# A change to a kernel

A Trainium2 kernel in Tile. Each change is traced through the code before it is run; then its result is given, and at the end why.

## The inputs

From the reference program:

~~~python
kernel_name = 'mk_hybrid_d1_jaxref_r4_5c62de'
~~~

The reference program's inputs, by name, type and shape:

~~~text
L0_attn_a_x: float32 [4, 512, 512]
L0_attn_a_gamma: float32 [512]
L0_attn_a_beta: float32 [512]
L0_attn_a_W1: float32 [128, 512]
L0_attn_a_b1: float32 [128]
L0_attn_a_W2: float32 [64, 128]
L0_attn_a_b2: float32 [64]
L0_attn_a_W3: float32 [1, 64]
L0_attn_a_b3: float32 [1]
L0_attn_a_Wqkv: float32 [192, 512]
L0_attn_a_bqkv: float32 [192]
L0_attn_a_Wout: float32 [512, 64]
L0_attn_a_bout: float32 [512]
L0_attn_b_W_attn: float32 [512, 1536]
L0_attn_b_W_proj: float32 [512, 512]
L0_attn_b_lambda_q1: float32 [512]
L0_attn_b_lambda_k1: float32 [512]
L0_attn_b_lambda_q2: float32 [512]
L0_attn_b_lambda_k2: float32 [512]
L0_ffn_w_gate_up: float32 [4096, 512]
L0_ffn_w_down: float32 [512, 2048]
~~~

## The kernel

This version passes the check below. Parts that the changes do not touch are left out, as marked.

~~~python
import heapq
from contextlib import ExitStack
import numpy as np
import concourse.bass as bass
import concourse.tile as tile
from concourse import mybir
from concourse._compat import with_exitstack
from concourse.masks import make_identity
F32 = mybir.dt.float32
F16 = mybir.dt.float16
I32 = mybir.dt.int32
U32 = mybir.dt.uint32
AF = mybir.ActivationFunctionType
ALU = mybir.AluOpType
AX = mybir.AxisListType
PSUM = bass.MemoryType.PSUM
DRAM = bass.MemoryType.DRAM
B, S, D = 4, 512, 512
NT = S // 128
KK = D // 128
INTER = 2048
NC = INTER // 128
TOPK = 51
ROUNDS = (TOPK + 7) // 8
GROUPS = (13, 13, 13, 12)
PAUSE = 1.0
EPS = 1e-5
R_BUFS = 8
LEAD = 6
SX = 2.0 ** 10
PK_G, PK_B, PK_B1, PK_B2, PK_W3, PK_B3, PK_M1, PK_M2, PK_N = 0, 4, 8, 9, 10, 11, 12, 13, 14
def _size(dt):
    return 2 if dt == F16 else 4
class Plan:
    STICK = 8.0
    DRAIN = 0.1
    PERIOD = 3.41333
    LAG = {"PE": 0.2, "ACT": 0.135, "DVE": 0.12, "POOL": 0.06, "SP": 0.1}
    class Engine:
        def __init__(self, plan, key, eng):
            self.plan, self.key, self.eng = plan, key, eng
        def __getattr__(self, op):
            return lambda *a, **k: self.plan.add(self.key, self.eng, op, a, k)
    def __init__(self, nc):
        self.tasks, self.tiles, self.tags = [], {}, {}
        self.behind = ((), 0.0)
        self.pause = {}
        E = mybir.EngineType
        self.kinds = {"PE": E.PE, "ACT": E.Activation, "DVE": E.DVE, "POOL": E.Pool, "SP": E.SP}
        engs = (("PE", nc.tensor), ("ACT", nc.scalar), ("DVE", nc.vector), ("POOL", nc.gpsimd), ("SP", nc.sync))
        self.engines = [self.Engine(self, k, e) for k, e in engs]
    @staticmethod
    def free(ap):
        n = 1
        for d in list(ap.shape)[1:]:
            n *= d
        return n
    def cost(self, key, op, a, k):
        free = self.free
        if key == "PE":
            n, m = free(a[0]), free(a[1])
            f32 = a[1].dtype == F32
            if op == "transpose":
                return n / 1200 + 0.0025, 128, 0
            w = 32 if m <= 32 else 64 if m <= 64 else 128
            t = (n / 1200 + 0.0027) * 2 if f32 else n / 2400 + 0.0027
            if w < 128:
                t += 0.024 if f32 else 0.012
            return t, w, (a[0].start_partition() or 0) // w if w < 128 else 0
        if key == "SP":
            return 0.48, 0, 0
        aps = [x for x in a if hasattr(x, "tensor")]
        n = max(free(x) for x in aps)
        ptrs = sum(free(x) == 1 for x in list(a[1:]) + list(k.values()) if hasattr(x, "tensor"))
        psum = any(x.space == PSUM for x in aps)
        if key == "ACT":
            if op == "copy":
                t = 0.04 if psum else 0.08 + (0.29 if n > 600 else 0)
            elif "accum_out" in k:
# ... lines 80 to 83 left out
        elif key == "DVE":
            fast = op in ("tensor_scalar", "tensor_copy") and not psum
            if op == "reciprocal":
                t = 0.055 + n * 0.0064
# ... lines 88 to 104 left out
    def span(ap):
        item = _size(ap.dtype)
        dims = list(ap.ap)
        lo = ap.offset
        if ap.space == DRAM:
            return 0, 1, lo * item, (lo + sum(s * (n - 1) for s, n in dims) + 1) * item
        p0 = ap.start_partition()
        lo -= p0 * dims[0][0] if lo >= dims[0][0] and dims[0][0] else 0
        return p0, p0 + ap.shape[0], lo * item, (lo + sum(s * (n - 1) for s, n in dims[1:]) + 1) * item
    def add(self, key, eng, op, a, k):
        i = len(self.tasks)
        deps, tiles = set(), []
        outs = [a[0]] + ([k["accum_out"]] if "accum_out" in k else [])
        ins = [x for x in list(a[1:]) + [v for n, v in k.items() if n != "accum_out"]]
        ins = [x.ap if isinstance(x, bass.IndirectOffsetOnAxis) else x for x in ins]
        for write, group in ((False, ins), (True, outs)):
            for x in group:
                if not hasattr(x, "tensor"):
                    continue
                name = x.tensor.name
                t = self.tiles.get(name)
                if t is None:
                    tag = getattr(x.tensor, "cap_key", None)
                    if tag is not None:
                        bufs = x.tensor.bufs or x.tensor.tag_meta.bufs
                        self.tags.setdefault(tag, [bufs, []])[1].append(name)
                    t = self.tiles[name] = {"tag": tag, "hist": [], "tasks": set()}
                tiles.append(name)
                r = self.span(x)
                keep = []
                for h in t["hist"]:
                    (p0, p1, b0, b1), j, w = h
                    hit = p0 < r[1] and r[0] < p1 and b0 < r[3] and r[2] < b1
                    if hit and (w or write):
                        if j != i:
                            deps.add(j)
                        if write and r[0] <= p0 and p1 <= r[1] and r[2] <= b0 and b1 <= r[3]:
                            continue
                    keep.append(h)
                keep.append((r, i, write))
                t["hist"] = keep
                t["tasks"].add(i)
        for j in self.behind[0]:
            deps.add(j)
            self.pause[j, i] = self.behind[1]
        self.behind = ((), 0.0)
        cost, width, col = self.cost(key, op, a, k)
        self.tasks.append((key, eng, op, a, k, deps, set(tiles), cost, width, col))
    def run(self, rank, edges, pre, tags, back=False, stick=0.0):
        tasks = self.tasks
        n = len(tasks)
        tags = {k: (b, list(reversed(t))) for k, (b, t) in tags.items()}
        left = {m: len(t["tasks"]) for m, t in self.tiles.items()}
        tagged = {m: t["tag"] for m, t in self.tiles.items()}
        waits = [pre[i] + sum(tagged[m] is not None for m in t[6]) for i, t in enumerate(tasks)]
        ready = [0.0] * n
        start = [0.0] * n
# ... lines 162 to 173 left out
        P = self.PERIOD
        def settle(i, t):
            if t > ready[i]:
                ready[i] = t
            waits[i] -= 1
            if not waits[i]:
                heapq.heappush(soon[tasks[i][0]], (ready[i], i))
        def place(tag, t):
            if tags[tag][1]:
                for j in self.tiles[tags[tag][1].pop()]["tasks"]:
                    settle(j, t)
        for tag, (bufs, _) in tags.items():
# ... lines 186 to 241 left out
    def issue(self, tc, rounds=5):
        tasks = self.tasks
        n = len(tasks)
        after, before = [[] for _ in range(n)], [[] for _ in range(n)]
        npre, nsuc = [0] * n, [0] * n
        self.xfer = [0.0] * n
        for i, t in enumerate(tasks):
            if t[2] == "dma_start":
                self.xfer[i] = self.free(t[3][0]) * t[3][0].shape[0] * _size(t[3][0].dtype) / 300e3
        for j, t in enumerate(tasks):
            for i in t[5]:
                k, kj = tasks[i][0], t[0]
                lag = 0.0 if k == kj == "PE" else self.LAG[k] + (0.05 if kj in ("PE", "POOL") else 0.0)
                if tasks[i][2] == "indirect_dma_start":
                    lag = 1.5
                lag = self.pause.get((i, j), lag)
                after[i].append((j, lag))
                before[j].append((i, lag + (1.6 + self.xfer[i] if self.xfer[i] else 0.0)))
                npre[j] += 1
                nsuc[i] += 1
        rank, t = [], 0.0
        for task in tasks:
            rank.append(t)
            if task[0] == "PE":
                t += task[7] * task[8] / 128
        best = None
        for r in range(rounds + 1):
            key = {m: min(rank[i] for i in t["tasks"]) for m, t in self.tiles.items()}
            tags = {k: (b, sorted(ms, key=key.get) if r else ms) for k, (b, ms) in self.tags.items()}
            order, start, length = self.run(rank, after, npre, tags, stick=self.STICK)
            if best is None or length < best[0]:
                best = (length, order)
            if r == rounds:
                break
            end = [start[i] + tasks[i][7] for i in range(n)]
            key = {m: max(end[i] for i in t["tasks"]) for m, t in self.tiles.items()}
            tags = {k: (b, sorted(ms, key=key.get, reverse=True)) for k, (b, ms) in self.tags.items()}
            _, bs, _ = self.run([-e for e in end], before, nsuc, tags, True)
            rank = [-(bs[i] + tasks[i][7]) for i in range(n)]
        order = best[1]
        with tc.manual_schedule(engines=set(self.kinds.values())):
            for i in order:
                _, eng, op, a, k = tasks[i][:5]
                getattr(eng, op)(*a, **k)
@with_exitstack
def hybrid_block(ctx: ExitStack, tc: tile.TileContext, I, out):
    nc = tc.nc
    plan = Plan(nc)
    T, A, V, P, SP = plan.engines
    ps = ctx.enter_context(tc.tile_pool(name="ps", bufs=3, space=PSUM))
    dram = ctx.enter_context(tc.tile_pool(name="dram", bufs=1, space=DRAM))
    cpool = ctx.enter_context(tc.tile_pool(name="const", bufs=1))
    pp = ctx.enter_context(tc.tile_pool(name="pairs", bufs=2))
    fp = ctx.enter_context(tc.tile_pool(name="ffn", bufs=2))
    def const(name, shape, dt=F32, pool=None):
        return (pool or cpool).tile(shape, dt, name=name, tag=name)
    def zt(name):
        return ps.tile([128, 512], F32, name=name, tag="z", bufs=7)
    def pzt(name):
        return ps.tile([128, 512], F32, name=name, tag="z", bufs=7)
    def simt(name):
        return ps.tile([128, 512], F32, name=name, tag="sim", bufs=1)
    def acct(name):
        return ps.tile([128, 512], F32, name=name, tag="z", bufs=7)
    def wtmp(name):
        return fp.tile([128, 512], F32, name=name, tag="pt", bufs=5)
    def mm(o, l, r, st, sp):
        T.matmul(o, l, r, start=st, stop=sp)
    ident = const("ident", [128, 128])
# ... lines 311 to 324 left out
    xa_d = [dram.tile([128, NT, D], F32, name=f"xa{b}", tag=f"xa{b}") for b in range(B)]
    kv_d = [dram.tile([S, 128], F32, name=f"kv{b}", tag=f"kv{b}") for b in range(B)]
    wf_d = [dram.tile([128, 2, 1536], F16, name=f"wf{c}", tag=f"wf{c}") for c in range(NC)]
    wx_d = [dram.tile([128, 2, 2, 512], F16, name=f"wx{c}", tag=f"wx{c}") for c in range(8)]
# ... lines 329 to 331 left out
    s_gu, s_d, s_a, s_p, s_w = (sc[:, i : i + 1] for i in range(5))
    c_tanh, c_down, c_exp, c_proj, c_kv, w_up, w_dn, c_nexp = (sc[:, i : i + 1] for i in range(5, 13))
    w2s = const("w2s", [128, 2, 64], F16)
    def top(dst, src, n):
        w = fp.tile([128, 4, 128], F32, name="diag", tag="ft", bufs=2)
        z = zt("top")
        for i in range(n):
            V.tensor_scalar(w[:, i, :], ident, src[:, i : i + 1], None, ALU.mult)
        mm(z[:, 0 : n * 128], ones, w[:, 0:n, :], True, True)
        V.tensor_reduce(dst, z[:, 0 : n * 128].rearrange("p (a n) -> p a n", n=128), AX.X, ALU.max)
    def pow2(dst, src, n):
        top(dst, src, n)
        d = dst.bitcast(I32)
        V.tensor_scalar(dst, dst, 1e-36, None, ALU.max)
        V.tensor_scalar(d, d, 0x7F800000, 1, ALU.bitwise_and, ALU.logical_shift_right)
        V.tensor_scalar(d, d, 127 << 22, None, ALU.add)
        V.tensor_scalar(d, d, 0x7F800000, None, ALU.bitwise_and)
    def rsqrt(y, x, u):
        yi = y.bitcast(I32)
        V.tensor_scalar(yi, x.bitcast(I32), 1, None, ALU.logical_shift_right)
        V.tensor_scalar(yi, yi, -1, 0x5F3759DF, ALU.mult, ALU.add)
        for _ in range(4):
            V.tensor_tensor(u, y, y, ALU.mult)
            V.scalar_tensor_tensor(u, u, -0.5, x, ALU.mult, ALU.mult)
            V.scalar_tensor_tensor(y, u, 1.5, y, ALU.add, ALU.mult)
    def prep_w2():
        b1 = pk[:, PK_B1 : PK_B1 + 1]
        V.scalar_tensor_tensor(ab1, b1, -1.0, b1, ALU.mult, ALU.max)
        j2 = fp.tile([128, 64], F32, name="j2", tag="ft", bufs=2)
        n1 = const("n1", [128, 1], pool=fp)
        A.activation(j2, w2t, AF.Square, accum_out=n1)
        pow2(pw[:, 4:5], n1, 1)
        V.reciprocal(ipw[:, 4:5], pw[:, 4:5])
        V.tensor_scalar(s_w, ipw[:, 4:5], 2.0 ** 12, None, ALU.mult)
        V.tensor_scalar(w_up, ipw[:, 4:5], 2.0 ** 26, None, ALU.mult)
        V.tensor_scalar(w_dn, pw[:, 4:5], 2.0 ** -26, None, ALU.mult)
        wn = fp.tile([128, 64], F32, name="w2n", tag="ft", bufs=2)
        V.tensor_scalar(wn, w2t, s_w, -1.0, ALU.mult, ALU.mult)
        V.tensor_copy(w2s[:, 0, :], wn)
        V.tensor_tensor(w2s[:, 1, :], wn, w2s[:, 0, :], ALU.subtract)
    def prep_scales():
        n2 = const("n2", [128, 68], pool=fp)
        loads = [I["wgu"][t * 128 : (t + 1) * 128] for t in range(32)]
# ... lines 375 to 383 left out
        nm = const("nm4", [128, 4], pool=fp)
# ... lines 385 to 396 left out
    def prep_lambda():
        yield 0
        dt_ = fp.tile([128, 2], F32, name="ldot", tag="ldot", bufs=1)
# ... lines 400 to 406 left out
        ev = fp.tile([128, 2], F32, name="lexp", tag="lexp", bufs=1)
        P.tensor_tensor(ev, ebase, dt_, ALU.pow)
        lm = fp.tile([128, 4], F32, name="lmv", tag="lmv", bufs=1)
# ... lines 410 to 422 left out
    def split(name, hi, lo, src, s):
        w = fp.tile([128, 512], F32, name=name, tag="pt", bufs=5)
        SP.dma_start(w, src)
        A.activation(hi, w, AF.Copy, scale=s)
        V.scalar_tensor_tensor(lo, w, s, hi, ALU.mult, ALU.subtract)
    def layernorm(name, src, dst, tiles):
        n, t0 = len(tiles), tiles[0]
        st = fp.tile([128, n, 6], F32, name=name + "st", tag="lnst", bufs=2)
        mv = fp.tile([128, n, 2], F32, name=name + "mv", tag="lnmv", bufs=2)
        rs = fp.tile([128, 4, n], F32, name=name + "rs", tag="lnrs", bufs=2)
        for i, t in enumerate(tiles):
            V.bn_stats(st[:, i, :], src[:, t, :])
        for i in range(n):
            V.bn_aggr(mv[:, i, :], st[:, i, :])
        V.tensor_scalar(rs[:, 0, :], mv[:, :, 1], EPS, SX ** -2.0, ALU.add, ALU.mult)
        rsqrt(rs[:, 1, :], rs[:, 0, :], rs[:, 3, :])
        V.scalar_tensor_tensor(rs[:, 2, :], mv[:, :, 0], -1.0, rs[:, 1, :], ALU.mult, ALU.mult)
        for i, t in enumerate(tiles):
            A.activation(dst[:, t, :], src[:, t, :], AF.Identity, scale=rs[:, 1, i : i + 1], bias=rs[:, 2, i : i + 1])
    st_a = {}
    def phase_a(b):
# ... lines 444 to 456 left out
        st = fp.tile([128, NT, 6], F32, name=f"ln0_{b}st", tag="lnst", bufs=2)
        mv = fp.tile([128, NT, 2], F32, name=f"ln0_{b}mv", tag="lnmv", bufs=2)
        rs = fp.tile([128, 8, NT], F32, name=f"ln0_{b}rs", tag="lnrs", bufs=2)
        n = 2 if b == 0 else NT
        for t0 in range(0, NT, n):
# ... lines 462 to 484 left out
        for k in range(KK):
# ... lines 486 to 488 left out
            gk, bk = pk[:, PK_G + k : PK_G + k + 1], pk[:, PK_B + k : PK_B + k + 1]
            if b == 0 and k % 2:
                V.tensor_scalar(xn[:, k, :], tp, gk, bk, ALU.mult, ALU.add)
            else:
                A.activation(xn[:, k, :], tp, AF.Identity, scale=gk, bias=bk)
            yield 1
        hp = zt(f"hp{b}")
        for k in range(KK):
            mm(hp, w1t[:, k, :], xn[:, k, :], k == 0, k == KK - 1)
        m1 = pp.tile([128, 8], F32, name=f"hm{b}", tag="hm", bufs=3)
        V.tensor_reduce(m1[:, 0:1], hp, AX.X, ALU.max, apply_absolute_value=True)
        V.tensor_tensor(m1[:, 0:1], m1[:, 0:1], ab1, ALU.add)
        top(m1[:, 1:2], m1[:, 0:1], 1)
# ... lines 502 to 507 left out
        V.tensor_scalar(m1[:, 6:7], m1[:, 3:4], pk[:, PK_B1 : PK_B1 + 1], None, ALU.mult)
        tr = bigt(f"ht{b}")
        tr, hc = tr[:, 0:2], tr[:, 2:4]
        A.activation(hc[:, 0, :], hp, AF.Copy, scale=m1[:, 3:4])
        A.activation(hc[:, 1, :], hp, AF.Identity, scale=m1[:, 3:4], bias=m1[:, 6:7])
        V.tensor_scalar(tr.bitcast(I32), hc.bitcast(I32), -8192, None, ALU.bitwise_and)
        hw = pp.tile([128, 2, S], F32, name=f"hw{b}", tag="hw", bufs=2)
        hv = hw.bitcast(F16).rearrange("p a (n t) -> p a n t", t=2)
        A.copy(hv[:, :, :, 1], tr)
        V.tensor_tensor(hv[:, :, :, 0], hc, tr, ALU.subtract)
        yield 4
        zp = zt(f"zp{b}")
        av = hw[:, 1, :].bitcast(F16).rearrange("p (g s k t) -> p g s k t", s=2, k=16, t=2)
        for n, (w, t) in enumerate(((0, 0), (1, 1), (0, 1))):
            for s in range(2):
                mm(zp[64 * s : 64 * s + 64, 0:256], w2s[:, w, :], av[:, :, s, :, t], n == 0, n == 2)
        zb = pp.tile([128, 256], F32, name=f"zb{b}", tag="zb", bufs=2)
        V.tensor_scalar(zb, zp[:, 0:256], -1.0, m1[:, 4:5], ALU.mult, ALU.add)
        w3 = pp.tile([128, 47], F32, name=f"w3{b}", tag="w3", bufs=3)
# ... lines 527 to 529 left out
        q = pp.tile([128, NT, 64], F32, name=f"q{b}", tag="q", bufs=3)
        kv = fp.tile([128, NT, 128], F32, name=f"kvs{b}", tag="pt", bufs=5)
        for t in range(NT):
            qp = zt(f"qp{b}_{t}")
            for k in range(KK):
                mm(qp[:, 0:192], xn[:, k, t * 128 : (t + 1) * 128], wqkv[:, k, :], k == 0, k == KK - 1)
            V.tensor_tensor(q[:, t, :], qp[:, 0:64], bqkv[:, 0:64], ALU.add)
            V.tensor_tensor(kv[:, t, :], qp[:, 64:192], bqkv[:, 64:192], ALU.add)
            yield 1
        SP.dma_start(kv_d[b].rearrange("(t p) e -> p t e", p=128), kv)
        st_a[b] = (hw, zb, w3, q)
    sims = {}
    row = [0]
    gathered = []
    topks = []
    def pair_group(b, it, k, g):
        hw, zb, _, _ = st_a[b]
        i1 = it * 128 + g * 32 + k
        m = pp.tile([128, 2, S], F32, name=f"m{b}_{i1}", tag="m", bufs=4)
        z = acct(f"z{b}_{i1}") if b == 0 and g % 2 else pzt(f"z{b}_{i1}")
        r = pp.tile([128, S], F32, name=f"r{b}_{i1}", tag="r", bufs=R_BUFS)
        V.tensor_scalar(m[:, 0, :], hw[:, 0, :], hw[:, 1, i1 : i1 + 1], None, ALU.min)
        V.tensor_scalar(m[:, 1, :], hw[:, 0, :], hw[:, 1, i1 + 16 : i1 + 17], None, ALU.min)
        mv = m.bitcast(F16).rearrange("p a (n t) -> p a n t", t=2)
        for n, (w, t) in enumerate(((0, 0), (1, 1), (0, 1))):
            for s in range(2):
                mm(z[64 * s : 64 * s + 64, :], w2s[:, w, :], mv[:, s, :, t], n == 0, n == 2)
        c = it * 64 + g * 16 + k
        A.activation(r, z, AF.Relu, bias=zb[:, c : c + 1])
        return r
    sims_open = {}
    def pair_sums(b, it, k, rr):
        w3 = st_a[b][2]
        if k == 0:
            sims_open[0] = simt(f"sim{b}_{it}")
        sim = sims_open[0]
        for g in range(4):
            mm(sim[32 * g : 32 * g + 32, :], w3[:, 15 - k : 47 - k], rr[g], k == 0, k == 15)
        if k < 15:
            return
        s = pp.tile([128, S], F32, name=f"sims{b}_{it}", tag="sims", bufs=2)
        A.activation(s, sim, AF.Identity, bias=pk[:, PK_B3 : PK_B3 + 1])
        dg = s[:, it * 128 : (it + 1) * 128]
        P.affine_select(dg, dg, [[-1, 128]], ALU.not_equal, 0.0, base=0, channel_multiplier=1)
        sims[b, it] = s
        topks.append([topk_tile(b, it), row[0], b])
    aos = {}
    def topk_tile(b, it):
        s = sims.pop((b, it))
        ix = pp.tile([128, 8 * ROUNDS], U32, name=f"ix{b}_{it}", tag="ix")
        idx = pp.tile([128, 4 * ROUNDS], U32, name=f"idx{b}_{it}", tag="idx", bufs=1)
        vm = pp.tile([128, 8 * ROUNDS], F32, name=f"vm{b}_{it}", tag="vm")
        q = st_a[b][3][:, it, :]
        sc_ = pp.tile([128, TOPK, 32], F32, name=f"sc{b}_{it}", tag="sc", bufs=1)
        gs = []
        for r in range(ROUNDS):
            sl = slice(8 * r, 8 * r + 8)
            V.max(vm[:, sl], s)
            plan.behind = (tuple(gathered), PAUSE)
            V.max_index(ix[:, sl], vm[:, sl], s)
            if r + 1 < ROUNDS:
                V.match_replace(s, vm[:, sl], s, -3.0e38)
            done = 0
            for part in range(2):
                cols = range(8 * r + 4 * part, min(8 * r + 4 * part + 4, TOPK))
                if not cols:
                    continue
                if part:
                    plan.behind = (tuple(gathered), PAUSE)
                    V.tensor_copy(idx[:, 4 * r : 4 * r + 4], ix[:, cols[0] : cols[0] + 4])
                for col in cols:
                    if not gs or j == GROUPS[len(gs) - 1]:
                        g, j = pp.tile([128, 13, 128], F32, name=f"g{b}_{it}_{len(gs)}", tag="g", bufs=5), 0
                        gs.append((g, col, GROUPS[len(gs)]))
                    at = idx[:, col - 4 * r - 4 : col - 4 * r - 3] if part else ix[:, col : col + 1]
                    P.indirect_dma_start(g[:, j, :], None, kv_d[b], bass.IndirectOffsetOnAxis(ap=at, axis=0))
                    j += 1
                    done += j == GROUPS[len(gs) - 1]
                gathered[:] = range(len(plan.tasks) - len(cols), len(plan.tasks))
            yield 2
            if done:
                w, lo, n = gs[-1 if j == GROUPS[len(gs) - 1] else -2]
                V.tensor_tensor(w[:, :n, 0:64], w[:, :n, 0:64], q.unsqueeze(1).to_broadcast([128, n, 64]), ALU.mult)
                V.tensor_tensor(sc_[:, lo : lo + n, :], w[:, :n, 0:32], w[:, :n, 32:64], ALU.add)
        mx = pp.tile([128, 2, 32], F32, name=f"mx{b}_{it}", tag="mx")
        c = float(1.0 / np.sqrt(2.0))
        def over(dst, scr, parts, op):
            cur, n = parts[0], parts[0].shape[1]
            for p in parts[1:]:
                k = p.shape[1]
                V.tensor_tensor(scr[:, 0:k], cur[:, 0:k], p, op)
                cur = scr
            while n > 2:
                k = n // 2
                V.tensor_tensor(scr[:, 0:k], scr[:, 0:k], scr[:, n - k : n], op)
                n -= k
            V.tensor_tensor(dst, scr[:, 0], scr[:, 1], op)
        scr = gs[0][0][:, :, 0:32]
        parts = [sc_[:, lo : lo + n, :] for _, lo, n in gs]
        over(mx[:, 0, :], scr, parts, ALU.max)
        V.tensor_tensor(sc_, sc_, mx[:, 0, :].unsqueeze(1).to_broadcast([128, TOPK, 32]), ALU.subtract)
        A.activation(sc_, sc_, AF.Exp, scale=c)
        over(mx[:, 1, :], scr, parts, ALU.add)
        yield 8
# ... lines 634 to 641 left out
        ao = pp.tile([128, 64], F32, name=f"ao{b}_{it}", tag="ao", bufs=8)
        pvs = [g[:, :n, 64:128] for g, _, n in gs]
        over(ao, pvs[0], pvs, ALU.add)
        V.tensor_tensor(
            ao.rearrange("p (d h) -> p d h", d=2), ao.rearrange("p (d h) -> p d h", d=2),
            mx[:, 1, :].unsqueeze(1).to_broadcast([128, 2, 32]), ALU.mult)
        aos[b, it] = ao
    def bigt(name, shape=(128, NT, D), dt=F32):
        return fp.tile(list(shape), dt, name=name, tag="big", bufs=5)
    def out_a(b):
        X = fp.tile([128, NT, D], F32, name=f"X{b}", tag="X", bufs=2)
        SP.dma_start(X, xa_d[b])
        for it in range(NT):
            tp = zt(f"aop{b}_{it}")
            T.transpose(tp[0:64, 0:128], aos.pop((b, it)), ident)
            at = fp.tile([65, 128], F32, name=f"at{b}_{it}", tag="hl", bufs=2)
            P.memset(at[64:65, :], 1.0)
            A.copy(at[0:64, :], tp[0:64, 0:128])
            yield 0.4
            op = zt(f"op{b}_{it}")
            mm(op, at, wout, True, True)
            V.tensor_tensor(X[:, it, :], op, X[:, it, :], ALU.add)
            yield 0.9
        return X
    def normed_t(name, X, zt=zt):
        xh = bigt(name + "xh")
        xt = bigt(name + "xt", (128, 2, KK, S), F16)
        for hf in range(2):
            tiles = range(2 * hf, 2 * hf + 2)
            layernorm(f"{name}{hf}", X, xh, tiles)
            yield 5
            for t in tiles:
                tp = zt(f"{name}t{t}")
                for k in range(KK):
                    T.transpose(tp[:, k * 128 : (k + 1) * 128], xh[:, t, k * 128 : (k + 1) * 128], ident)
                tv = tp.rearrange("p (k n) -> p k n", k=KK)
                cs = slice(t * 128, (t + 1) * 128)
                A.copy(xt[:, 0, :, cs], tv)
                V.tensor_tensor(xt[:, 1, :, cs], tv, xt[:, 0, :, cs], ALU.subtract)
                yield 0.5
        return xt
    PARTS = ((0, 0), (0, 1), (1, 0))
    def ffn(name, X, first=False):
        xt = yield from normed_t(name, X)
        H = S // 2
        def down(acc, h, w, c):
            for n, (i, j) in enumerate(PARTS):
                for t in range(2):
                    mm(acc[t], h[:, i, t * 128 : (t + 1) * 128], w[:, j, :], c == 0 and n == 0, c == NC - 1 and n == 2)
                yield 0.43
        def load_wd(nm, c):
            w = fp.tile([128, 2, 512], F16, name=f"{name}{nm}{c}", tag="wd", bufs=3)
            SP.dma_start(w, wf_d[c][:, :, 1024:1536])
            return w
        def add(acc, t0):
            for t in range(2):
                V.scalar_tensor_tensor(X[:, t0 + t, :], acc[t], c_down, X[:, t0 + t, :], ALU.mult, ALU.add)
        hk = fp.tile([128, NC, 2, H], F16, name=f"{name}hk", tag="hk", bufs=1)
        acc = [acct(f"{name}a{t}") for t in range(2)]
        for c in range(NC):
            w = fp.tile([128, 2, 2, KK, 128], F16, name=f"{name}w{c}", tag="wgu", bufs=2)
            wr = w.rearrange("p h g k m -> p h (g k m)")
            if first:
                wd = fp.tile([128, 2, 512], F16, name=f"{name}wd{c}", tag="wd", bufs=3)
                for q in range(3):
                    cs = slice(q * 512, q * 512 + 512)
                    o = wd if q == 2 else wr[:, :, cs]
                    split(f"{name}wr{c}_{q}", o[:, 0], o[:, 1], I["wf"][c, :, cs], s_d if q == 2 else s_gu)
                SP.dma_start(wf_d[c][:, :, 0:1024], wr)
                SP.dma_start(wf_d[c][:, :, 1024:1536], wd)
            else:
                SP.dma_start(wr, wf_d[c][:, :, 0:1024])
                wd = load_wd("wd", c)
            gu = []
            for g in range(2):
                z = zt(f"{name}z{c}_{g}")
                n = 0
                for (i, j) in PARTS:
                    for k in range(KK):
                        mm(z, w[:, i, g, k, :], xt[:, j, k, :], n == 0, n == 11)
                        n += 1
                    yield 0.86
                gu.append(z)
            t = fp.tile([128, S], F32, name=f"{name}t{c}", tag="ft", bufs=2)
            A.activation(t, gu[0], AF.Tanh, scale=c_tanh)
            V.scalar_tensor_tensor(t, t, 1.0, gu[0], ALU.add, ALU.mult)
            V.scalar_tensor_tensor(t, gu[1], 2.0 ** -35, t, ALU.mult, ALU.mult)
            ha = fp.tile([128, 2, H], F16, name=f"{name}h{c}", tag="fh", bufs=3)
            for h, ts_ in ((ha, slice(0, H)), (hk[:, c], slice(H, S))):
                A.copy(h[:, 0, :], t[:, ts_])
                V.tensor_tensor(h[:, 1, :], t[:, ts_], h[:, 0, :], ALU.subtract)
            if c:
                yield from down(acc, *last)
            last = (ha, wd, c)
        yield from down(acc, *last)
        add(acc, 0)
        acc = [acct(f"{name}b{t}") for t in range(2)]
        for c in range(NC):
            yield from down(acc, hk[:, c], load_wd("we", c), c)
        add(acc, 2)
    def serial(*gens):
        for g in gens:
            yield from g()
    def attn_b(name, X, first=False, late=False):
        z_ = pzt if late else zt
        s_cost = 0.8 if late else 1.2
        PT, ppool, ptag = (R_BUFS, pp, "r") if late else (5, fp, "pt")
        xt = yield from normed_t(name, X, z_)
        def load_wx(w, c, s):
            if first:
                for j in range(2):
                    split(f"{name}wr{c}_{j}", w[:, 0, j], w[:, 1, j], I["wx"][:, 2 * c + j, :], s)
                SP.dma_start(wx_d[c], w)
            else:
                SP.dma_start(w, wx_d[c])
        qk_d = []
        for g in range(4):
            w = fp.tile([128, 2, 2, KK, 128], F16, name=f"{name}wq{g}", tag="wgu", bufs=2)
            load_wx(w.rearrange("p h j k m -> p h j (k m)"), g, s_a)
            qk_d.append(dram.tile([2, 2, 128, S], F16, name=f"{name}qkd{g}", tag="qkd", bufs=8))
            for a in range(2):
                z = z_(f"{name}qk{g}_{a}")
                n = 0
                for (i, j) in PARTS:
                    for k in range(KK):
                        mm(z, w[:, i, a, k, :], xt[:, j, k, :], n == 0, n == 11)
                        n += 1
                hl = fp.tile([128, 2, S], F16, name=f"{name}hl{g}_{a}", tag="hl", bufs=2)
                cs = 2.0 ** -13 if a == 0 else c_kv
                A.activation(hl[:, 0, :], z, AF.Copy, scale=cs)
                V.scalar_tensor_tensor(hl[:, 1, :], z, cs, hl[:, 0, :], ALU.mult, ALU.subtract)
                SP.dma_start(qk_d[g][a].rearrange("h p n -> p h n"), hl)
                yield 2.6
        def load2(nm, c, s):
            w = bigt(name + nm, (128, 2, 2, 2, 512), F16)
            for kp in range(2):
                load_wx(w[:, kp], c + kp, s)
            return w
        def rows(z, l, w, t):
            n = 0
            for (i, j) in PARTS:
                for k in range(KK):
                    mm(z, l[:, i, k, t * 128 : (t + 1) * 128], w[:, k // 2, j, k % 2, :], n == 0, n == 11)
                    n += 1
        v = bigt(name + "v", (128, NT, D))
        ws = load2("wv", 4, s_a)
        for t in range(NT):
            z = z_(f"{name}v{t}")
            rows(z, xt, ws, t)
            A.copy(v[:, t, :], z)
            yield 2.6
        def stack(g):
            if late:
                qs = pp.tile([98, 4, S], F16, name=f"{name}qs{g}", tag="m", bufs=4)
                ks = pp.tile([98, 4, S], F16, name=f"{name}ks{g}", tag="g", bufs=5)
            else:
                qks = bigt(f"{name}qks{g}", (98, 2, 4, S), F16)
                qs, ks = qks[:, 0], qks[:, 1]
            for dst, a, order in ((qs, 0, (0, 0, 1)), (ks, 1, (0, 1, 0))):
                for r, part in enumerate(order):
                    SP.dma_start(dst[32 * r : 32 * r + 32], qk_d[g][a, part].rearrange("(h r) n -> r h n", h=4))
            P.memset(ks[96:98], 2.0 ** 11)
            nm = fp.tile([128, 3, 4, 4], F32, name=f"{name}nm{g}", tag="nm", bufs=2)
            for h in range(4):
                for t in range(NT):
                    z = z_(f"{name}s{g}_{h}_{t}")
                    mm(z, qs[0:96, h, t * 128 : (t + 1) * 128], ks[0:96, h, :], True, True)
                    V.tensor_reduce(nm[:, 0, h, t : t + 1], z, AX.X, ALU.max)
                    if True:
                        V.tensor_scalar(nm[:, 2, h, t : t + 1], nm[:, 0, h, t : t + 1], c_nexp, None, ALU.mult)
                        A.activation(z, z, AF.Exp, scale=c_exp, bias=nm[:, 2, h, t : t + 1], accum_out=nm[:, 1, h, t : t + 1])
                    yield s_cost
            yield 1.5
            n = 32
            ms = fp.tile([128, 2 * n], F32, name=f"{name}ms{g}", tag="ms", bufs=2)
            mh = fp.tile([128, n], F16, name=f"{name}mh{g}", tag="mh", bufs=2)
            nf = nm.rearrange("p a h t -> p (a h t)")
            V.tensor_scalar(nf[:, 0:16], nf[:, 0:16], -(2.0 ** -11), None, ALU.mult)
            V.tensor_scalar(nf[:, 16:32], nf[:, 16:32], 2.0 ** -9, None, ALU.mult)
            V.reciprocal(nf[:, 16:32], nf[:, 16:32])
            V.tensor_copy(mh, nf[:, 0:n])
            V.tensor_copy(ms[:, 0:n], mh)
            V.tensor_tensor(ms[:, n : 2 * n], nf[:, 0:n], mh, ALU.subtract)
            zm = z_(f"{name}mt{g}")
            T.transpose(zm[0 : 2 * n, 0:128], ms, ident)
            mr = fp.tile([2 * n, 128], F16, name=f"{name}mr{g}", tag="mr", bufs=2)
            A.copy(mr, zm[0 : 2 * n, 0:128])
            for part in range(2):
                SP.dma_start(qs[96 + part : 97 + part].rearrange("o h (t n) -> o (h t) n", n=128), mr[n * part : n * part + 16, :])
            stacks.append((qs, ks, mr))
        stacks = []
        pre = serial(*(lambda g=g: stack(g) for g in range(4)))
        for _ in range(4 * LEAD):
            yield next(pre)
        at = bigt(name + "ao", (128, 2, KK, S), F16)
        def products(o, st, pt, l):
            for h in range(4):
                mm(o[32 * h : 32 * h + 32, :], l(h), pt[h], st == 0, st == NT - 1)
            return 0.85
        def finish(st, pt, av, g):
            yield products(av, st, pt, lambda h: v[:, st, (4 * g + h) * 32 : (4 * g + h + 1) * 32])
        for g in range(4):
            qs, ks, mr = stacks[g]
            av = (simt if late else acct)(f"{name}av{g}")
            last = None
            for st in range(NT):
                pt = [ppool.tile([128, S], F32, name=f"{name}pt{g}_{st}_{h}", tag=ptag, bufs=PT) for h in range(4)]
                for h in range(4):
                    z = z_(f"{name}st{g}_{st}_{h}")
                    mm(z, ks[:, h, st * 128 : (st + 1) * 128], qs[:, h, :], True, True)
                    A.activation(pt[h], z, AF.Exp, scale=c_exp)
                    yield s_cost
                    yield next(pre, 0)
                    if last and h == PT - 5:
                        yield from finish(*last)
                last = (st, pt, av, g)
            yield from finish(*last)
            rl = fp.tile([128, S], F32, name=f"{name}rl{g}", tag="ft", bufs=2)
            z = z_(f"{name}rb{g}")
            for t in range(NT):
                mm(z[:, t * 128 : (t + 1) * 128], sel[:, t, :], mr, True, True)
            A.activation(rl, z, AF.Copy, scale=2.0 ** -19)
            V.tensor_tensor(rl, av, rl, ALU.mult)
            A.copy(at[:, 0, g, :], rl)
            V.tensor_tensor(at[:, 1, g, :], rl, at[:, 0, g, :], ALU.subtract)
            yield 0
        ws = load2("wp", 6, s_p)
        for t in range(NT):
            z = z_(f"{name}p{t}")
            rows(z, at, ws, t)
            V.scalar_tensor_tensor(X[:, t, :], z, c_proj, X[:, t, :], ALU.mult, ALU.add)
            yield 2.6
    def weave(*parts):
        at = [p[2] for p in parts]
        live = set(range(len(parts)))
        while live:
            i = min(live, key=lambda j: (at[j], j))
            c = next(parts[i][0], None)
            if c is None:
                live.discard(i)
            else:
                at[i] += c / parts[i][1]
                yield c
    def emit(gen):
        for _ in gen:
            pass
    def step_topks(flush=-1):
        for t in list(topks):
            while t[2] <= flush or t[1] <= row[0]:
                c = next(t[0], None)
                if c is None:
                    topks.remove(t)
                    break
                t[1] += c
    def pairs(b):
        last = None
        for it in range(NT):
            for k in range(16):
                row[0] += 1
                step_topks()
                rr = []
                for g in range(4):
                    rr.append(pair_group(b, it, k, g))
                    yield 0.65
                    if g == 0 and last:
                        pair_sums(*last)
                        yield 0.86
                last = (b, it, k, rr)
        pair_sums(*last)
        yield 0.86
        if b == B - 1:
            step_topks(b)
    def store(b):
        SP.dma_start(out[b].rearrange("(t p) d -> p t d", p=128), X.pop(b))
    X = {}
    def start(b):
        step_topks(b)
        X[b] = yield from out_a(b)
    def f1(b, **kw):
        return lambda: ffn(f"f{b}", X[b], **kw)
    def at(b, **kw):
        return lambda: attn_b(f"b{b}", X[b], **kw)
    def f2(b):
        def g():
            yield from ffn(f"e{b}", X[b])
            store(b)
        return g
    prep_w2()
    emit(phase_a(0))
    emit(weave((pairs(0), 1, 0), (serial(lambda: phase_a(1), prep_scales, prep_lambda), 0.3, 0)))
    main = serial(lambda: pairs(1), lambda: pairs(2), lambda: pairs(3))
    side = serial(
        lambda: start(0),
        lambda: weave((f1(0, first=True)(), 1, 0), (phase_a(2), 0.2, 20)),
        at(0, first=True),
        lambda: weave((f2(0)(), 1, 0), (phase_a(3), 0.2, 20)),
        lambda: start(1), f1(1), at(1), f2(1), lambda: start(2), f1(2))
    emit(weave((main, 1, 0), (side, 1.8, 100)))
    emit(start(3))
    emit(weave((at(2, late=True)(), 1, 0), (f1(3)(), 1, 20)))
    emit(weave((serial(at(3, late=True), f2(3)), 1, 0), (f2(2)(), 1, 20)))
    plan.issue(tc)
def _layouts(v):
    f = {k[3:]: np.ascontiguousarray(np.asarray(a)) for k, a in v.items()}
    perm = np.array([2 * h + d for d in range(2) for h in range(32)])
    wqkv = f["attn_a_Wqkv"].reshape(3, 64, D)[:, perm].reshape(192, D)
    bqkv = f["attn_a_bqkv"].reshape(3, 64)[:, perm].reshape(1, 192)
    kt = lambda w: w.T.reshape(KK, 128, -1).transpose(1, 0, 2)
    m1 = np.tile(np.repeat(np.array([1.0, 0.0], np.float32), 16), 4)[:, None]
    pk = np.concatenate(
        [f["attn_a_gamma"].reshape(KK, 128).T, f["attn_a_beta"].reshape(KK, 128).T, f["attn_a_b1"][:, None],
         np.tile(f["attn_a_b2"], 2)[:, None], np.tile(f["attn_a_W3"][0], 2)[:, None],
         np.broadcast_to(f["attn_a_b3"], (128, 1)), m1, 1.0 - m1], axis=1)
    wa = np.concatenate([kt(f["attn_a_W1"]).reshape(128, -1), kt(wqkv).reshape(128, -1), np.broadcast_to(bqkv, (128, 192))], axis=1)
    sel = np.zeros((2, 32, NT, 4, 32), np.float16)
    for h in range(4):
        for t in range(NT):
            sel[:, 16 + 4 * h + t, t, h] = 1.0
    sel = sel.reshape(64, NT, 128)
    wgu, wdn = f["ffn_w_gate_up"], f["ffn_w_down"]
    g = wgu.reshape(2, NC, 128, KK, 128).transpose(1, 4, 0, 3, 2).reshape(NC, 128, 1024)
    d = wdn.T.reshape(NC, 128, D)
    wat, wpr = f["attn_b_W_attn"], f["attn_b_W_proj"]
    c = np.arange(256).reshape(4, 4, 16)
    cols = []
    for t in range(4):
        for o in (0, 256):
            cols.append(np.concatenate([np.concatenate([c[t, h] + o, c[t, h] + o + 512]) for h in range(4)]))
    wx = [wat[:, i].reshape(KK, 128, 128).transpose(1, 0, 2).reshape(128, 512) for i in cols]
    wx += [wat[k * 128 : (k + 1) * 128, 1024:] for k in range(KK)]
    wx += [wpr[k * 128 : (k + 1) * 128] for k in range(KK)]
    lam = np.concatenate([f["attn_b_lambda_" + n] for n in ("q1", "q2", "k1", "k2")])[None]
    r = {
        "x": f["attn_a_x"], "pk": pk, "wa": wa, "sel": sel,
        "wout": np.concatenate([f["attn_a_Wout"][:, perm].T, f["attn_a_bout"][None]]), "w2t": f["attn_a_W2"].T,
        "wgu": wgu, "wdn": wdn, "wat": wat.T, "wpr": wpr, "wf": np.concatenate([g, d], axis=2),
        "wx": np.stack(wx, axis=1), "lam": lam,
    }
    return {k: np.ascontiguousarray(a) for k, a in r.items()}
def kernel(**inputs):
    import concourse.bacc as bacc
    from concourse.bass_utils import run_bass_kernel_spmd
    arrays = _layouts(inputs)
    nc = bacc.Bacc("TRN2", target_bir_lowering=False, num_devices=1)
    I = {k: nc.dram_tensor(k, a.shape, mybir.dt.from_np(a.dtype), kind="ExternalInput").ap() for k, a in arrays.items()}
    out = nc.dram_tensor("out", (B, S, D), F32, kind="ExternalOutput").ap()
    with tile.TileContext(nc, schedule_with_timeline_sim=True) as tc:
        hybrid_block(tc, I, out)
    r = run_bass_kernel_spmd(nc, [arrays], core_ids=[0])
    return r.results[0]["out"]
~~~

## The check

Each version is built for the chip and then run in the instruction-level simulator with its race detector on. The run must end, and the outputs must be finite and agree with the reference within bounds. A version can fail by a data race, a semaphore race, a deadlock, NaN or inf, wrong values, a read of memory that it has not written, or a refusal by the build. The simulator fills memory that was never written with NaN and refuses most reads of bytes that still belong to an earlier tile. Tile gives a tile its slot at its first write; tiles of one tag take their slots in the order in which the code first writes them, while other ready work may be reordered; a deadlock over slots is found when the kernel is built.

## Change 1, to the kernel above

~~~diff
--- before.py
+++ after.py
@@ -25,7 +25,7 @@
 GROUPS = (13, 13, 13, 12)
 PAUSE = 1.0
 EPS = 1e-5
-R_BUFS = 8
+R_BUFS = 12
 LEAD = 6
 SX = 2.0 ** 10
 PK_G, PK_B, PK_B1, PK_B2, PK_W3, PK_B3, PK_M1, PK_M2, PK_N = 0, 4, 8, 9, 10, 11, 12, 13, 14
@@ -545,7 +545,7 @@
     def pair_group(b, it, k, g):
         hw, zb, _, _ = st_a[b]
         i1 = it * 128 + g * 32 + k
-        m = pp.tile([128, 2, S], F32, name=f"m{b}_{i1}", tag="m", bufs=4)
+        m = pp.tile([128, 2, S], F32, name=f"m{b}_{i1}", tag="m", bufs=6)
         z = acct(f"z{b}_{i1}") if b == 0 and g % 2 else pzt(f"z{b}_{i1}")
         r = pp.tile([128, S], F32, name=f"r{b}_{i1}", tag="r", bufs=R_BUFS)
         V.tensor_scalar(m[:, 0, :], hw[:, 0, :], hw[:, 1, i1 : i1 + 1], None, ALU.min)
@@ -572,7 +572,7 @@
         dg = s[:, it * 128 : (it + 1) * 128]
         P.affine_select(dg, dg, [[-1, 128]], ALU.not_equal, 0.0, base=0, channel_multiplier=1)
         sims[b, it] = s
-        topks.append([topk_tile(b, it), row[0], b])
+        topks.append([topk_tile(b, it), row[0], b * NT + it])
     aos = {}
     def topk_tile(b, it):
         s = sims.pop((b, it))
@@ -648,10 +648,8 @@
         aos[b, it] = ao
     def bigt(name, shape=(128, NT, D), dt=F32):
         return fp.tile(list(shape), dt, name=name, tag="big", bufs=5)
-    def out_a(b):
-        X = fp.tile([128, NT, D], F32, name=f"X{b}", tag="X", bufs=2)
-        SP.dma_start(X, xa_d[b])
-        for it in range(NT):
+    def out_a(b, X, tiles):
+        for it in tiles:
             tp = zt(f"aop{b}_{it}")
             T.transpose(tp[0:64, 0:128], aos.pop((b, it)), ident)
             at = fp.tile([65, 128], F32, name=f"at{b}_{it}", tag="hl", bufs=2)
@@ -662,83 +660,80 @@
             mm(op, at, wout, True, True)
             V.tensor_tensor(X[:, it, :], op, X[:, it, :], ALU.add)
             yield 0.9
-        return X
+    def normed_half(name, X, xh, xt, hf, zt=zt):
+        tiles = range(2 * hf, 2 * hf + 2)
+        layernorm(f"{name}{hf}", X, xh, tiles)
+        yield 5
+        for t in tiles:
+            tp = zt(f"{name}t{t}")
+            for k in range(KK):
+                T.transpose(tp[:, k * 128 : (k + 1) * 128], xh[:, t, k * 128 : (k + 1) * 128], ident)
+            tv = tp.rearrange("p (k n) -> p k n", k=KK)
+            cs = slice(t * 128, (t + 1) * 128)
+            A.copy(xt[:, 0, :, cs], tv)
+            V.tensor_tensor(xt[:, 1, :, cs], tv, xt[:, 0, :, cs], ALU.subtract)
+            yield 0.5
     def normed_t(name, X, zt=zt):
         xh = bigt(name + "xh")
         xt = bigt(name + "xt", (128, 2, KK, S), F16)
         for hf in range(2):
-            tiles = range(2 * hf, 2 * hf + 2)
-            layernorm(f"{name}{hf}", X, xh, tiles)
-            yield 5
-            for t in tiles:
-                tp = zt(f"{name}t{t}")
-                for k in range(KK):
-                    T.transpose(tp[:, k * 128 : (k + 1) * 128], xh[:, t, k * 128 : (k + 1) * 128], ident)
-                tv = tp.rearrange("p (k n) -> p k n", k=KK)
-                cs = slice(t * 128, (t + 1) * 128)
-                A.copy(xt[:, 0, :, cs], tv)
-                V.tensor_tensor(xt[:, 1, :, cs], tv, xt[:, 0, :, cs], ALU.subtract)
-                yield 0.5
+            yield from normed_half(name, X, xh, xt, hf, zt)
         return xt
     PARTS = ((0, 0), (0, 1), (1, 0))
-    def ffn(name, X, first=False):
-        xt = yield from normed_t(name, X)
+    def ffn(name, X, first=False, ahead=lambda hf: ()):
         H = S // 2
+        xh = bigt(name + "xh")
+        xt = bigt(name + "xt", (128, 2, KK, S), F16)
         def down(acc, h, w, c):
             for n, (i, j) in enumerate(PARTS):
                 for t in range(2):
                     mm(acc[t], h[:, i, t * 128 : (t + 1) * 128], w[:, j, :], c == 0 and n == 0, c == NC - 1 and n == 2)
                 yield 0.43
-        def load_wd(nm, c):
-            w = fp.tile([128, 2, 512], F16, name=f"{name}{nm}{c}", tag="wd", bufs=3)
-            SP.dma_start(w, wf_d[c][:, :, 1024:1536])
-            return w
-        def add(acc, t0):
+        for hf in range(2):
+            yield from ahead(hf)
+            yield from normed_half(name, X, xh, xt, hf)
+            ts_ = slice(hf * H, hf * H + H)
+            acc = [acct(f"{name}a{hf}_{t}") for t in range(2)]
+            for c in range(NC):
+                id_ = f"{hf}_{c}"
+                w = fp.tile([128, 2, 2, KK, 128], F16, name=f"{name}w{id_}", tag="wgu", bufs=2)
+                wr = w.rearrange("p h g k m -> p h (g k m)")
+                wd = fp.tile([128, 2, 512], F16, name=f"{name}wd{id_}", tag="wd", bufs=3)
+                if first and hf == 0:
+                    for q in range(3):
+                        cs = slice(q * 512, q * 512 + 512)
+                        o = wd if q == 2 else wr[:, :, cs]
+                        split(f"{name}wr{c}_{q}", o[:, 0], o[:, 1], I["wf"][c, :, cs], s_d if q == 2 else s_gu)
+                    SP.dma_start(wf_d[c][:, :, 0:1024], wr)
+                    SP.dma_start(wf_d[c][:, :, 1024:1536], wd)
+                else:
+                    SP.dma_start(wr, wf_d[c][:, :, 0:1024])
+                    SP.dma_start(wd, wf_d[c][:, :, 1024:1536])
+                z = zt(f"{name}z{id_}")
+                for g in range(2):
+                    if g:
+                        plan.behind = ((gate_end,), 0.0)
+                    n = 0
+                    for (i, j) in PARTS:
+                        for k in range(KK):
+                            mm(z[:, g * H : g * H + H], w[:, i, g, k, :], xt[:, j, k, ts_], n == 0, n == 11)
+                            n += 1
+                        gate_end = len(plan.tasks) - 1
+                        yield 0.43
+                gate, up = z[:, 0:H], z[:, H : 2 * H]
+                t = fp.tile([128, H], F32, name=f"{name}t{id_}", tag="ft", bufs=2)
+                A.activation(t, gate, AF.Tanh, scale=c_tanh)
+                V.scalar_tensor_tensor(t, t, 1.0, gate, ALU.add, ALU.mult)
+                V.scalar_tensor_tensor(t, up, 2.0 ** -35, t, ALU.mult, ALU.mult)
+                h = fp.tile([128, 2, H], F16, name=f"{name}h{id_}", tag="fh", bufs=3)
+                A.copy(h[:, 0, :], t)
+                V.tensor_tensor(h[:, 1, :], t, h[:, 0, :], ALU.subtract)
+                if c:
+                    yield from down(acc, *last)
+                last = (h, wd, c)
+            yield from down(acc, *last)
             for t in range(2):
-                V.scalar_tensor_tensor(X[:, t0 + t, :], acc[t], c_down, X[:, t0 + t, :], ALU.mult, ALU.add)
-        hk = fp.tile([128, NC, 2, H], F16, name=f"{name}hk", tag="hk", bufs=1)
-        acc = [acct(f"{name}a{t}") for t in range(2)]
-        for c in range(NC):
-            w = fp.tile([128, 2, 2, KK, 128], F16, name=f"{name}w{c}", tag="wgu", bufs=2)
-            wr = w.rearrange("p h g k m -> p h (g k m)")
-            if first:
-                wd = fp.tile([128, 2, 512], F16, name=f"{name}wd{c}", tag="wd", bufs=3)
-                for q in range(3):
-                    cs = slice(q * 512, q * 512 + 512)
-                    o = wd if q == 2 else wr[:, :, cs]
-                    split(f"{name}wr{c}_{q}", o[:, 0], o[:, 1], I["wf"][c, :, cs], s_d if q == 2 else s_gu)
-                SP.dma_start(wf_d[c][:, :, 0:1024], wr)
-                SP.dma_start(wf_d[c][:, :, 1024:1536], wd)
-            else:
-                SP.dma_start(wr, wf_d[c][:, :, 0:1024])
-                wd = load_wd("wd", c)
-            gu = []
-            for g in range(2):
-                z = zt(f"{name}z{c}_{g}")
-                n = 0
-                for (i, j) in PARTS:
-                    for k in range(KK):
-                        mm(z, w[:, i, g, k, :], xt[:, j, k, :], n == 0, n == 11)
-                        n += 1
-                    yield 0.86
-                gu.append(z)
-            t = fp.tile([128, S], F32, name=f"{name}t{c}", tag="ft", bufs=2)
-            A.activation(t, gu[0], AF.Tanh, scale=c_tanh)
-            V.scalar_tensor_tensor(t, t, 1.0, gu[0], ALU.add, ALU.mult)
-            V.scalar_tensor_tensor(t, gu[1], 2.0 ** -35, t, ALU.mult, ALU.mult)
-            ha = fp.tile([128, 2, H], F16, name=f"{name}h{c}", tag="fh", bufs=3)
-            for h, ts_ in ((ha, slice(0, H)), (hk[:, c], slice(H, S))):
-                A.copy(h[:, 0, :], t[:, ts_])
-                V.tensor_tensor(h[:, 1, :], t[:, ts_], h[:, 0, :], ALU.subtract)
-            if c:
-                yield from down(acc, *last)
-            last = (ha, wd, c)
-        yield from down(acc, *last)
-        add(acc, 0)
-        acc = [acct(f"{name}b{t}") for t in range(2)]
-        for c in range(NC):
-            yield from down(acc, hk[:, c], load_wd("we", c), c)
-        add(acc, 2)
+                V.scalar_tensor_tensor(X[:, 2 * hf + t, :], acc[t], c_down, X[:, 2 * hf + t, :], ALU.mult, ALU.add)
     def serial(*gens):
         for g in gens:
             yield from g()
@@ -792,7 +787,7 @@
             yield 2.6
         def stack(g):
             if late:
-                qs = pp.tile([98, 4, S], F16, name=f"{name}qs{g}", tag="m", bufs=4)
+                qs = pp.tile([98, 4, S], F16, name=f"{name}qs{g}", tag="m", bufs=6)
                 ks = pp.tile([98, 4, S], F16, name=f"{name}ks{g}", tag="g", bufs=5)
             else:
                 qks = bigt(f"{name}qks{g}", (98, 2, 4, S), F16)
@@ -852,7 +847,7 @@
                     A.activation(pt[h], z, AF.Exp, scale=c_exp)
                     yield s_cost
                     yield next(pre, 0)
-                    if last and h == PT - 5:
+                    if last and h == min(PT - 5, 3):
                         yield from finish(*last)
                 last = (st, pt, av, g)
             yield from finish(*last)
@@ -893,9 +888,9 @@
                     topks.remove(t)
                     break
                 t[1] += c
-    def pairs(b):
+    def pairs(b, tiles=range(NT)):
         last = None
-        for it in range(NT):
+        for it in tiles:
             for k in range(16):
                 row[0] += 1
                 step_topks()
@@ -910,15 +905,19 @@
         pair_sums(*last)
         yield 0.86
         if b == B - 1:
-            step_topks(b)
+            step_topks(b * NT + NT - 1)
     def store(b):
         SP.dma_start(out[b].rearrange("(t p) d -> p t d", p=128), X.pop(b))
     X = {}
     def start(b):
-        step_topks(b)
-        X[b] = yield from out_a(b)
+        yield 0
+        X[b] = fp.tile([128, NT, D], F32, name=f"X{b}", tag="X", bufs=2)
+        SP.dma_start(X[b], xa_d[b])
     def f1(b, **kw):
-        return lambda: ffn(f"f{b}", X[b], **kw)
+        def ahead(hf):
+            step_topks(b * NT + 2 * hf + 1)
+            yield from out_a(b, X[b], range(2 * hf, 2 * hf + 2))
+        return serial(lambda: start(b), lambda: ffn(f"f{b}", X[b], ahead=ahead, **kw))
     def at(b, **kw):
         return lambda: attn_b(f"b{b}", X[b], **kw)
     def f2(b):
@@ -928,17 +927,15 @@
         return g
     prep_w2()
     emit(phase_a(0))
-    emit(weave((pairs(0), 1, 0), (serial(lambda: phase_a(1), prep_scales, prep_lambda), 0.3, 0)))
-    main = serial(lambda: pairs(1), lambda: pairs(2), lambda: pairs(3))
+    emit(weave((pairs(0, range(0, 2)), 1, 0), (serial(prep_scales, prep_lambda), 0.5, 0)))
+    main = serial(lambda: weave((pairs(0, range(2, 4)), 1, 0), (phase_a(1), 0.3, 0)), lambda: pairs(1), lambda: pairs(2), lambda: pairs(3))
     side = serial(
-        lambda: start(0),
-        lambda: weave((f1(0, first=True)(), 1, 0), (phase_a(2), 0.2, 20)),
+        lambda: weave((f1(0, first=True), 1, 0), (phase_a(2), 0.2, 60)),
         at(0, first=True),
         lambda: weave((f2(0)(), 1, 0), (phase_a(3), 0.2, 20)),
-        lambda: start(1), f1(1), at(1), f2(1), lambda: start(2), f1(2))
-    emit(weave((main, 1, 0), (side, 1.8, 100)))
-    emit(start(3))
-    emit(weave((at(2, late=True)(), 1, 0), (f1(3)(), 1, 20)))
+        lambda: f1(1), at(1), f2(1), lambda: f1(2))
+    emit(weave((main, 1, 0), (side, 1.6, 150)))
+    emit(weave((at(2, late=True)(), 1, 0), (f1(3), 1, 20)))
     emit(weave((serial(at(3, late=True), f2(3)), 1, 0), (f2(2)(), 1, 20)))
     plan.issue(tc)
 def _layouts(v):
~~~

### Trace

1. Hunks in order.
   - `R_BUFS` 8→12: tag "r".
   - tag "m" 4→6 in `pair_group`.
   - `topks` key `b`→`b * NT + it`.
   - `out_a(b, X, tiles)`: X comes from outside.
   - `normed_half` is split from `normed_t`.
   - `ffn` makes two full passes over the chunks. "hk" is dropped, gate and up share one PSUM bank `z`, and `plan.behind` is set before up.
   - late `qs` "m" 6.
   - `finish` at `h == min(PT - 5, 3)`.
   - `pairs(b, tiles)`, and the flush number at its end.
   - `start`/`f1`: X tile, `ahead`, and `f1` returns a generator.
   - Top-level weaves: pairs(0) split, phase_a(1) moved, rates and offsets changed.

2. Space. "r" gains 4 × 2048 = 8192 bytes and "m" gains 2 × 4096 = 8192, in all 16384. "hk" was `[128, NC, 2, H]` F16 = 16·2·256·2 = 16384 bytes, now gone. Late `qs` is 4·512·2 = 4096, equal to an "m" slot. "ft" keeps 2 KiB because of `rl` and `diag`. Net growth is zero.

3. Late attention with PT = 12. Would `h == PT - 5` = 7 never fire? `min(7, 3)` = 3 fires on the last h. Then 4 old and 4 new "r" tiles are live, 8 of 12. For PT = 5 it is `min(0, 3)` = 0, as before: 4 old plus 1 new makes 5. Closed.

4. Keys of `topks`. Keys run 0..15. `step_topks` compares `t[2] <= flush`. `f1(b)` flushes `b * NT + 2 * hf + 1`: for b = 0, 1 then 3; for b = 2, 9 then 11. `pairs(3)` flushes 15. Each call drains a listed generator fully, so `aos` exists, provided `pair_sums` for that tile was already traced.

5. That condition, in weave time. One row costs 4·0.65 + 0.86 = 3.46. pairs(0, 2..3) is 32 rows ≈ 111. phase_a(1) at rate 0.3 adds at most about 33 before pairs ends, and phase_a's full cost is partly in left-out lines. The side starts at 150; the first half of `ffn` costs 2.6 + 6 + 16·(0.86 + 1.29) ≈ 43, so `ahead(1)` comes near 150 + 43/1.6 ≈ 177. Tiles 0 and 1 come from the first weave, tiles 2 and 3 by about 144. Closed for b = 0.

6. Later batches. Main is near 131 after batch 0, then adds 221 per batch: about 353, 574, 795. Side batch 0: 86 + phase_a taken as 20 + attention about 227 + f2 about 81 + 20 again = 434, /1.6 = 271, so f1(1) is near 421, after 353. f1(2) is near 421 + 394/1.6 ≈ 667, after 574. f1(3) is after main. phase_a(2) ends near 216, before pairs(2) at 353; phase_a(3) ends before 421, ahead of pairs(3) at 574. `st_a[b]` is filled each time. "ao" with 8 slots holds at most two batches here.

7. Generators and lambdas. `f1` returns `serial(...)`, a generator: `weave((f1(0, first=True), 1, 0), ...)` and `(f1(3), 1, 20)` use it bare, and `lambda: f1(1)` is called by `serial`. `at` and `f2` are still callables. `lambda: ffn(f"f{b}", X[b], ...)` runs after `start(b)` sets `X[b]`. `f2` uses the default `ahead`, `yield from ()`. Names hold.

8. X and LayerNorm. `SP.dma_start(X[b], xa_d[b])` writes all of X; `out_a` adds tiles 0, 1 before half 0 and 2, 3 before half 1. Half 0 ends with a write to `X[:, 0 + t]` only, so half 1 normalises untouched tiles 2, 3. `xt` columns `ts_` are exactly those `normed_half` wrote. "X" holds two batches: X2 and X3 at the end, X0 stored before X1 starts.

9. Shared bank. `z[:, 0:H]` and `z[:, H:2 * H]` are 1 KiB each, one 2 KiB bank. The Trainium skill (PSUM page) says a starting matmul clears the bits of the whole bank on the quadrants that it writes, and not the data; a second group opened there before the first ends would make the first overwrite. Can up start early? `add` orders only overlapping bytes, so not by that. But `plan.behind = ((gate_end,), 0.0)` is followed at once by the first up matmul, with no yield between, and `gate_end` is gate's matmul n = 11. Gate's 12 chain through write-after-write, and up's follow its first the same way. PSUM writes on TensorE land in issue order, as that page states. Gate is complete before the clear. Closed by that line.

10. Does `A.activation(t, gate, AF.Tanh)` collide with up's matmuls in that bank? The plan does not order them, so tanh may be issued between up matmuls. The bank is one tile, and Tile orders any same-bank pair on two engines within a tensor, so PE and ScalarE take turns in issue order; the PSUM page allows a synchronised read amid a group. Gate's data survives the bit clear. A cycle cannot form, since every wait points backward in the issue list. `up` is read after its last matmul by byte overlap. Slower, not wrong.

11. Down chain. At c = 0 `down` is skipped; at c = 1 it uses `last` with c = 0, start at n = 0; the final call has c = 15, stop at n = 2. `acc` has two separate banks. In half 1, c = 0 skips the stale `last`. `h` columns t·128 stay below 256.

12. DRAM. In the first run, half 0 writes `wf_d[c]` in two column ranges; half 1 takes the `else` branch and reads them. Same tile, so the read is ordered after the write's completion. `s_gu`, `s_d` come from prep_scales, emitted in the first weave; its body is partly left out.

13. Slots. "z": two accumulators and one z per ffn, less than the earlier two z. "hl": `at` of f1(3) and one attention `hl`, 2 of 2. "wd": two per ffn, of 3; f2(2), about 81 long, ends before f2(3) follows an attention well above 130. "wgu": one per generator.

14. "big": `xh` now lives into half 1. at(2) holds xt, v, wv = 3, plus 2 from ffn = 5 of 5. phase_a(2) was shifted to offset 60, past `xh`'s last use near 52. phase_a(3) starts at 20 while `xh` lives to about 46; phase_a's tile count is left out. If a slot is short, phase_a waits on ffn, which takes no data from that phase_a, though both also take "z" slots. No cycle is visible.

15. Weighing. No certain fault was found. The riskiest access is up's starting matmul in gate's bank, closed by `plan.behind = ((gate_end,), 0.0)`. What remains is a slot shortage in "big" through unseen phase_a lines. The forecast is a pass.

Verdict before the run: it passes the check (chance of passing: 83 in 100).

### Result

The version passed the check.

## Why change 1 passed

A near version read memory that it had not written, or went out of bounds:

~~~text
RuntimeError: Attempt to read data for psum tensor b2av0_5244 (id: 1689) accessed memory that's potentially conflicting with
  - sim3_3_4601 (line 303, id: 1497)
~~~

From that version to this one:

~~~diff
--- before.py
+++ after.py
@@ -848,5 +848,5 @@
                     yield s_cost
                     yield next(pre, 0)
-                    if last and h == PT - 5:
+                    if last and h == min(PT - 5, 3):
                         yield from finish(*last)
                 last = (st, pt, av, g)
~~~

The change raises `R_BUFS` to 12, and late attention sets `PT` from it. `PT - 5` becomes 7, while `h` runs only 0 to 3. In the near version `if last and h == PT - 5:` therefore never fires, and only the `finish` after the `st` loop runs, with `st` 3. Its matmuls have `st == 0` false, so no matmul of the group starts `av`. Late `av` comes from `simt`, a tag with one slot that `sim3_3` held before.

The message names that pair: a read for `b2av0_5244` in memory of `sim3_3_4601`. Likely the reader is the first accumulating matmul; the message does not name the instruction. The rule comes from code and PSUM page together: `start` is `st == 0`, and a matmul without it adds wherever an earlier matmul left the bit set.

`min(PT - 5, 3)` gives 3. Passes `st` 1 to 3 then finish 0 to 2, and the trailing call finishes 3, so every group starts its bank. In the order in which the code adds the tasks, at most 8 of 12 "r" slots are held. In the kernel before, `R_BUFS = 8` made `PT - 5` equal 3, which protected the same line. On a chip the near version would also lose three of four products per group (not run).

The trace in hindsight. The forecast was right. Step 3 decided it: 7 never fires and 3 does; it did not follow the missed calls to the unstarted bank.

Step 5's "16·(0.86 + 1.29) ≈ 43" is false: six yields of 0.43 make 2.58, so a half is about 70.5 and `ahead(1)` comes near 194. Step 6 inherits this: "86" is 141, "81" is 136, "near 421" about 480, "near 667" about 795, and "near 216" about 232; the order holds. Step 13's "about 81" is also 136, still under late attention's 176. Step 14's "near 52" is about 79, so offset 60 is not past `xh`; "about 46" is about 74. Its slot margin, resting on left-out `phase_a` lines, is settled by the pass, since a deadlock over slots is found when the kernel is built.

To carry over. When a buffer-count constant changes, evaluate each loop condition computed from it over the loop's real range, and check that the accumulation step with `start` true is still issued.
